# A change to a kernel

A Trainium2 kernel in Tile for eight cores. Each change is traced through the code before it is run; then its result is given, and at the end why.

## The inputs

From the reference program:

~~~python
kernel_name = 'mk_prb_d1_jaxref_r8_29ecdc'
_drawn_inputs = setup_float32
def setup_float32(seed: int=0):
    np.random.seed(seed)
    _w = jnp.asarray
    def _L0_attn_setup():
        import jax, jax.numpy as jnp
        import numpy as np
        B, T, C, H = (2, 256, 128, 16)
        D = C // H
        def _alibi_slopes(n_heads):
            return 2.0 ** (-(8.0 / n_heads) * jnp.arange(1, n_heads + 1, dtype=jnp.float32))
        key = jax.random.key(0)
        k1, k2, k3 = jax.random.split(key, 3)
        return {'x': jax.random.normal(k1, (B, T, C), dtype=jnp.float32), 'w_attn': jax.random.normal(k2, (C, 3 * C), dtype=jnp.float32) * 0.02, 'b_attn': jnp.zeros((3 * C,), dtype=jnp.float32), 'w_proj': jax.random.normal(k3, (C, C), dtype=jnp.float32) * 0.02, 'b_proj': jnp.zeros((C,), dtype=jnp.float32)}
    _L0_attn_in = _L0_attn_setup()
    def _L0_ffn_setup():
        import jax, jax.numpy as jnp
        import numpy as np
        E, H, I = (8, 128, 512)
        B, S = (4, 256)
        key = jax.random.key(0)
        k0, k1, k2, k3 = jax.random.split(key, 4)
        s = 0.02
        return {'hidden_states': jax.random.normal(k0, (B, S, H), dtype=jnp.float32), 'w1': jax.random.normal(k1, (E, H, I), dtype=jnp.float32) * s, 'b1': jnp.zeros((E, I), dtype=jnp.float32), 'w2': jax.random.normal(k2, (E, I, H), dtype=jnp.float32) * s, 'b2': jnp.zeros((E, H), dtype=jnp.float32), 'wr': jax.random.normal(k3, (H, E), dtype=jnp.float32) * s, 'br': jnp.zeros((E,), dtype=jnp.float32)}
    _L0_ffn_in = _L0_ffn_setup()
    _d = {'L0_attn_x': _L0_attn_in['x'], 'L0_attn_w_attn': _L0_attn_in['w_attn'], 'L0_attn_b_attn': _L0_attn_in['b_attn'], 'L0_attn_w_proj': _L0_attn_in['w_proj'], 'L0_attn_b_proj': _L0_attn_in['b_proj'], 'L0_ffn_w1': _L0_ffn_in['w1'], 'L0_ffn_b1': _L0_ffn_in['b1'], 'L0_ffn_w2': _L0_ffn_in['w2'], 'L0_ffn_b2': _L0_ffn_in['b2'], 'L0_ffn_wr': _L0_ffn_in['wr'], 'L0_ffn_br': _L0_ffn_in['br']}
    _x0 = _d['L0_attn_x']
    _d['L0_attn_x'] = jax.random.normal(jax.random.fold_in(jax.random.key(0), 1), (8, 512, 128), dtype=_x0.dtype)
    del _x0
    return _d
def setup_float32(seed=0):
    import zlib
    import numpy as np
    out = dict(_drawn_inputs(seed))
    spreads = {'L0_attn_b_attn': (0.0, 0.382),
     'L0_attn_b_proj': (0.0, 0.1),
     'L0_ffn_b1': (0.0, 0.631),
     'L0_ffn_b2': (0.0, 0.1),
     'L0_ffn_br': (0.0, 0.1)}
    factors = {'L0_attn_w_attn': 3.866}
    for name, (base, spread) in spreads.items():
        noise = np.random.default_rng([zlib.crc32(name.encode()), seed]).standard_normal(out[name].shape)
        drawn = base * np.exp(spread * noise) if base else spread * noise
        out[name] = jnp.asarray(drawn.astype(out[name].dtype))
    for name, factor in factors.items():
        out[name] = (out[name] * factor).astype(out[name].dtype)
    return out
def setup_inputs():
    return {k: jnp.asarray(v).astype(jnp.bfloat16) for k, v in setup_float32(0).items()}
~~~

## The kernel

This version passes the check below.

~~~python
import ml_dtypes
import numpy as np
import concourse.bass as bass
from concourse import mybir
from concourse.replica_groups import (
    PhysicalAddress,
    get_dma_mask_from_physical,
    logical_to_physical_core_id,
)
BF = mybir.dt.bfloat16
F16 = mybir.dt.float16
F32 = mybir.dt.float32
I32 = mybir.dt.int32
U32 = mybir.dt.uint32
AF = mybir.ActivationFunctionType
OP = mybir.AluOpType
AX = mybir.AxisListType
ET = mybir.EngineType
T, C, H, D = 512, 128, 16, 8
E, I = 8, 512
W = 64
ND = 7
NW = E + ND
S = NW * W
SC = float(1.0 / np.sqrt(8.0))
NF = 34
BIG = 1024.0
def input_shard_spec():
    return {"L0_attn_x": (("core_a", "core_b", "hbm"), None, None)}
def _bf(a):
    return np.asarray(a, dtype=np.float32).astype(ml_dtypes.bfloat16)
def _consts():
    p = np.arange(128)
    cb = np.zeros((128, 400), np.float32)
    cb[:, 0:128] = np.eye(128)
    cb[:, 128:256] = p[:, None] < p[None, :]
    cb[:, 256:384] = 1.0
    for h in range(H):
        lim = 71.0 - 32.0 * 2.0 ** (-(8.0 / H) * (h + 1))
        cb[8 * h : 8 * h + 8, 384 + h] = 1000 * SC / lim
    cf = np.zeros((128, 144), np.float32)
    cf[:, 80:144] = (np.arange(8)[None, :] <= np.arange(8)[:, None]).reshape(1, 64)
    cf[:, 0:8] = p[:, None] + 128 * np.arange(8)[None, :]
    cf[:, 8:16] = np.arange(8)[None, :]
    cf[:, 16:24] = 64 * np.arange(8)[None, :]
    cf[:, 24:80] = np.tile(64.0 * (1 + np.arange(7)), 8)[None, :]
    pos = np.arange(T)
    r = np.arange(1, 16)
    feat = np.zeros((NF, T + 2), np.float32)
    feat[0, 0:T] = 1.0
    feat[1, 0:T] = pos - pos % 2
    feat[2, 0:T] = pos % 2
    feat[3:18, 0:T] = pos[None, :] // 32 == r[:, None]
    feat[18:33, 0:T] = -BIG * (pos[None, :] // 32 < r[:, None])
    feat[33, 0:T] = 1.0
    feat[0, T] = 1.0
    feat[33, T + 1] = 1.0
    aug = np.zeros((NF - 1, 2, 4, 4, 32), np.float32)
    for h in range(H):
        g, j = divmod(h, 4)
        s = 2.0 ** (-(8.0 / H) * (h + 1)) * np.sqrt(8.0)
        s1 = float(_bf(s))
        s2 = float(_bf(s - s1))
        s3 = float(_bf(s - s1 - s2))
        for i, v in enumerate((s1, s2, s3)):
            aug[0, 0, g, j, 8 + i] = v
            aug[0, 0, g, j, 11 + i] = v
            aug[1, 1, g, j, 8 + i] = 1.0
            aug[2, 1, g, j, 11 + i] = 1.0
        aug[1, 0, g, j, 14] = -1.0
        aug[0, 1, g, j, 14] = s1
        for i in range(15):
            aug[3 + i, 1, g, j, 15 + i] = 1.0
            aug[18 + i, 0, g, j, 15 + i] = 1.0
    es = np.zeros((8, 512), np.float32)
    for e in range(8):
        es[e, 64 * e : 64 * e + 64] = 1.0
    ft = np.einsum("rap,rt->pat", aug[1:, :, 0].reshape(NF - 2, 2, 128), feat[1 : NF - 1, 0:T])
    return _bf(cb), cf, _bf(feat), _bf(aug.reshape(NF - 1, 1024)), _bf(es), _bf(ft)
def kernel(tc, ins, outs):
    nc = tc.nc
    x = ins["L0_attn_x"]
    out = outs[0]
    cb_n, cf_n, feat_n, aug_n, es_n, ft_n = _consts()
    cb_d = nc.inline_tensor(cb_n, name="c_bf")
    cf_d = nc.inline_tensor(cf_n, name="c_f32")
    feat_d = nc.inline_tensor(feat_n, name="c_feat")
    aug_d = nc.inline_tensor(aug_n, name="c_aug")
    es_d = nc.inline_tensor(es_n, name="c_es")
    ft_d = nc.inline_tensor(ft_n.reshape(128, 1024), name="c_ft")
    mult, add, sub = OP.mult, OP.add, OP.subtract
    tri_of = lambda c: c[:, 80:144].rearrange("p (e i) -> p e i", i=8)
    with (
        tc.sbuf_pool(name="sb", bufs=1) as sb,
        tc.sbuf_pool(name="pp", bufs=8) as pp,
        tc.psum_pool(name="ps", bufs=1) as ps,
        tc.manual_schedule(engines={ET.PE, ET.Activation, ET.DVE}),
    ):
        def t(shape, dt, name):
            return sb.tile(shape, dt, name=name)
        def misc(shape, dt, name):
            return ps.tile(shape, dt, name=name, tag="misc", bufs=2)
        nc.scalar.preload_act_table_set("natural_log_exp_and_others")
        xs = t([128, 4, 128], BF, "xs")
        nc.sync.dma_start(out=xs[:], in_=x[0].rearrange("(p k) c -> p k c", k=4))
        cb = t([128, 400], BF, "cb")
        nc.scalar.dma_start(out=cb[:], in_=cb_d[:, :])
        wa = t([128, 384], BF, "wa")
        nc.sync.dma_start(out=wa[:], in_=ins["L0_attn_w_attn"][:, :])
        wr = t([128, 8], BF, "wr")
        nc.sync.dma_start(out=wr[:], in_=ins["L0_ffn_wr"][:, :])
        ident, ustr, ones = cb[:, 0:128], cb[:, 128:256], cb[:, 256:384]
        lim = cb[:, 384:400]
        wu = t([128, 512], BF, "wu")
        nc.vector.memset(wu[:].bitcast(U32), 0)
        eps = t([128, 1], F32, "eps")
        nc.vector.memset(eps[:], 1e-5)
        augl = t([128, 2, 4, 4, 32], BF, "augl")
        nc.vector.memset(augl[:].rearrange("r a g j d -> r (a g j d)").bitcast(U32), 0)
        feat = t([128, T + 2], BF, "feat")
        nc.vector.memset(feat[:].bitcast(U32), 0)
        nc.scalar.dma_start(out=feat[0:NF], in_=feat_d[:, :])
        nc.scalar.dma_start(
            out=augl[0 : NF - 1].rearrange("r a g j d -> r (a g j d)"), in_=aug_d[:, :]
        )
        ba = ins["L0_attn_b_attn"]
        nc.sync.dma_start(
            out=augl[NF - 1 : NF, :, :, :, 0:8].rearrange("r a g j d -> r (a g j) d"),
            in_=ba[0:256].rearrange("(r n d) -> r n d", r=1, d=8),
        )
        wqk = t([128, 2, 4, 4, 32], BF, "wqk")
        nc.gpsimd.memset(wqk[:].rearrange("p a g j d -> p (a g j d)").bitcast(U32), 0)
        nc.gpsimd.tensor_copy(
            out=wqk[:, :, :, :, 0:8].rearrange("p a g j d -> p (a g j) d"),
            in_=wa[:, 0:256].rearrange("p (n d) -> p n d", d=8),
        )
        bcol = t([128, 3], BF, "bcol")
        nc.sync.dma_start(out=bcol[:], in_=ba[:].rearrange("(a p) -> p a", p=128))
        v = t([128, 4, 16, 32], BF, "v")
        nc.gpsimd.memset(v[:].rearrange("p k h d -> p (k h d)").bitcast(U32), 0)
        nc.gpsimd.memset(v[:].rearrange("p k h d -> p (k h) d")[:, :, 8:9], 1.0)
        cf = t([128, 144], F32, "cf")
        nc.sync.dma_start(out=cf[:], in_=cf_d[:, :])
        iop, io8, e64 = cf[:, 0:8], cf[:, 8:16], cf[:, 16:24]
        thr = cf[:, 24:80].rearrange("p (e i) -> p e i", i=7)
        ft = t([128, 2, T], BF, "ft")
        nc.sync.dma_start(out=ft[:].rearrange("p a t -> p (a t)"), in_=ft_d[:, :])
        brb = t([128, 8], BF, "brb")
        nc.gpsimd.dma_start(out=brb[:], in_=ins["L0_ffn_br"][:].partition_broadcast(128))
        wp = t([128, 128], BF, "wp")
        nc.sync.dma_start(out=wp[:], in_=ins["L0_attn_w_proj"][:, :])
        w1s = t([128, 8, 512], BF, "w1s")
        w2s = t([128, 8, 4, 128], BF, "w2s")
        nc.sync.dma_start(out=w1s[:], in_=ins["L0_ffn_w1"].rearrange("e h i -> h e i"))
        nc.sync.dma_start(
            out=w2s[:], in_=ins["L0_ffn_w2"].rearrange("e (p k) c -> p e k c", k=4)
        )
        e8 = t([128, S], BF, "e8")
        nc.gpsimd.memset(e8[:, 0:512].bitcast(U32), 0)
        nc.gpsimd.dma_start(out=e8[0:8, 0:512], in_=es_d[:, :])
        b1s = t([128, 512], BF, "b1s")
        nc.gpsimd.memset(b1s[:].bitcast(U32), 0)
        nc.gpsimd.dma_start(out=b1s[0:8, :], in_=ins["L0_ffn_b1"][:, :])
        b2s = t([128, 128], BF, "b2s")
        nc.gpsimd.memset(b2s[:].bitcast(U32), 0)
        nc.gpsimd.dma_start(out=b2s[0:8, :], in_=ins["L0_ffn_b2"][:, :])
        bpb = t([128, 128], BF, "bpb")
        nc.gpsimd.dma_start(out=bpb[:], in_=ins["L0_attn_b_proj"][:].partition_broadcast(128))
        iot = t([128, S], F16, "iot")
        nc.gpsimd.iota(
            iot[:], pattern=[[1, S]], base=0, channel_multiplier=0,
            allow_small_or_imprecise_dtypes=True,
        )
        ones16 = t([128, 128], F16, "ones16")
        nc.gpsimd.memset(ones16[:], 1.0)
        id16 = t([128, 128], F16, "id16")
        nc.gpsimd.tensor_copy(out=id16[:], in_=ident)
        xb = t([128, 4, 128], F32, "xb")
        band = t([128, 896], F32, "band")
        nc.gpsimd.memset(band[:], 0.0)
        nc.gpsimd.affine_select(
            out=band[:], in_=band[:], pattern=[[-1, 896]], compare_op=OP.is_ge, fill=-1e30,
            base=384, channel_multiplier=1,
        )
        st = t([128, 4, 6], F32, "st")
        mv = t([128, 4, 2], F32, "mv")
        for k in range(4):
            nc.vector.bn_stats(out=st[:, k, :], in_=xs[:, k, :])
        for k in range(4):
            nc.vector.bn_aggr(out=mv[:, k, :], in_=st[:, k, :])
        lnv = t([128, 4], F32, "lnv")
        rstd = t([128, 4], F32, "rstd")
        def warm(n, tag="misc"):
            wu_ps = ps.tile([128, 512], F32, name="wu_ps", tag=tag, bufs=2)
            for i in range(n):
                nc.tensor.matmul(
                    wu_ps[:], lhsT=wu[:, 0:128], rhs=wu[:], start=True, stop=True
                )
        def aug_mm(dst, a, g):
            nc.tensor.matmul(
                dst, lhsT=augl[:, a, g].rearrange("r j d -> r (j d)"), rhs=feat[:, 0:T],
                start=True, stop=False,
            )
        def w_mm(dst, a, g, rhs, start):
            nc.tensor.matmul(
                dst, lhsT=wqk[:, a, g].rearrange("p j d -> p (j d)"), rhs=rhs,
                start=start, stop=True,
            )
        bc8 = [128, 4, 8]
        m8 = t([128, 4, 8], F32, "m8")
        msk = t([128, 4, 8], BF, "msk")
        gate = t([128, 4], F32, "gate")
        ge = t([128, 4], F32, "ge")
        lg = t(bc8, F32, "lg")
        ix = t(bc8, U32, "ix")
        def route_logits():
            l1 = t(bc8, F32, "l1")
            nc.vector.tensor_tensor(
                out=l1[:], in0=mv[:, :, 0:1].to_broadcast(bc8),
                in1=rt_ps[:, 4:5, :].to_broadcast(bc8), op=mult,
            )
            nc.vector.tensor_tensor(out=l1[:], in0=rt_ps[:, 0:4, :], in1=l1[:], op=sub)
            nc.vector.tensor_tensor(
                out=l1[:], in0=l1[:], in1=rstd[:].unsqueeze(2).to_broadcast(bc8), op=mult
            )
            nc.vector.tensor_tensor(
                out=lg[:], in0=l1[:], in1=brb[:].unsqueeze(1).to_broadcast(bc8), op=add
            )
        def route_max():
            for k in range(4):
                nc.vector.max(out=m8[:, k, :], in_=lg[:, k, :])
            for k in range(4):
                nc.vector.max_index(out=ix[:, k, :], in_max=m8[:, k, :], in_values=lg[:, k, :])
        def route_mask():
            ef = t([128, 4], F32, "ef")
            nc.vector.tensor_copy(out=ef[:], in_=ix[:, :, 0])
            gt = t([128, 4], F32, "gt")
            nc.vector.tensor_tensor(out=gt[:], in0=m8[:, :, 1], in1=m8[:, :, 0], op=sub)
            nc.vector.tensor_tensor(
                out=msk[:], in0=io8.unsqueeze(1).to_broadcast(bc8),
                in1=ef[:].unsqueeze(2).to_broadcast(bc8), op=OP.is_equal,
            )
            nc.scalar.activation(out=ge[:], in_=gt[:], func=AF.Exp)
        def gates():
            nc.vector.tensor_scalar(out=ge[:], in0=ge[:], scalar1=1.0, scalar2=None, op0=add)
            nc.vector.reciprocal(out=gate[:], in_=ge[:])
        babs = t([128, 2], F32, "babs")
        limb = t([128, 16], F32, "limb")
        def bias_bound():
            nc.vector.tensor_reduce(
                out=babs[:], in_=bcol[:, 0:2].unsqueeze(2), axis=AX.X, op=OP.max,
                apply_absolute_value=True,
            )
            nc.vector.tensor_scalar(
                out=limb[:], in0=lim, scalar1=babs[:, 1:2], scalar2=None, op0=mult
            )
        warm(5, "y")
        xT_ps = misc([128, 512], BF, "xT_ps")
        for k in range(4):
            nc.tensor.transpose(xT_ps[:, k * 128 : k * 128 + 128], xs[:, k, :], ident)
        nc.scalar.activation(out=lnv[:], in_=mv[:, :, 1], func=AF.Ln, bias=eps[:])
        nc.scalar.activation(out=rstd[:], in_=lnv[:], func=AF.Exp, scale=-0.5)
        xT = t([128, 512], BF, "xT")
        nc.scalar.activation(out=xT[:], in_=xT_ps[:], func=AF.Copy)
        warm(3, "y")
        rt_ps = misc([128, 5, 8], F32, "rt_ps")
        for k in range(4):
            nc.tensor.matmul(
                rt_ps[:, k, :], lhsT=xT[:, k * 128 : k * 128 + 128], rhs=wr[:],
                start=True, stop=True,
            )
        nc.tensor.matmul(rt_ps[:, 4, :], lhsT=ones, rhs=wr[:], start=True, stop=True)
        pq0 = [ps.tile([128, 512], F32, name=f"pq0{a}", tag="sc", bufs=2) for a in range(2)]
        for a in (1, 0):
            aug_mm(pq0[a][:], a, 0)
        xn = t([128, 4, 128], BF, "xn")
        xnT = t([128, 512], BF, "xnT")
        xn_v = xnT[:].rearrange("p (a k) -> p a k", k=4)
        for h in range(2):
            xnT_ps = ps.tile([128, 2, 128], BF, name="xnT_ps", tag="y" if h else "misc", bufs=2)
            for k in (2 * h, 2 * h + 1):
                nc.vector.tensor_scalar(
                    out=xn[:, k, :], in0=xs[:, k, :], scalar1=mv[:, k, 0:1],
                    scalar2=rstd[:, k : k + 1], op0=sub, op1=mult,
                )
                nc.tensor.transpose(xnT_ps[:, k % 2, :], xn[:, k, :], ident)
            dst, src = xn_v[:, :, 2 * h : 2 * h + 2], xnT_ps[:].rearrange("p k a -> p a k")
            if h == 0:
                nc.scalar.activation(out=dst, in_=src, func=AF.Copy)
            else:
                route_logits()
                bias_bound()
                nc.vector.tensor_copy(out=dst, in_=src)
        route_max()
        ck = [ps.tile([128, 512], F32, name=f"ck{a}", tag="y", bufs=2) for a in range(2)]
        mx = [t([128, 1], F32, f"mx{a}") for a in range(2)]
        qk = t([128, 4, 2, 512], BF, "qk")
        for a in (1, 0):
            nc.tensor.matmul(
                ck[a][:], lhsT=wa[:, a * 128 : a * 128 + 128], rhs=xnT[:], start=True, stop=True
            )
            w_mm(pq0[a][:], a, 0, xnT[:], False)
            nc.scalar.activation(out=qk[:, 0, a], in_=pq0[a][:], func=AF.Copy)
            nc.vector.tensor_reduce(
                out=mx[a][:], in_=ck[a][:], axis=AX.X, op=OP.max, apply_absolute_value=True
            )
        bnr = t([128, 16], BF, "bnr")
        nc.vector.scalar_tensor_tensor(
            out=bnr[:], in0=lim, scalar=mx[1][:], in1=limb[:], op0=mult, op1=add
        )
        bnl = t([128, 1], BF, "bnl")
        nc.vector.tensor_tensor(out=bnl[:], in0=mx[0][:], in1=babs[:, 0:1], op=add)
        col_ps = misc([128, 2, 4, 2], F32, "col_ps")
        for i in range(2):
            for g in range(4):
                for a in range(2):
                    nc.tensor.matmul(
                        col_ps[:, i, g, a : a + 1],
                        lhsT=augl[:, a, g].rearrange("r j d -> r (j d)"),
                        rhs=feat[:, T + i : T + i + 1], start=True, stop=True,
                    )
        cols = t([128, 2, 4, 2], F32, "cols")
        nc.scalar.activation(out=cols[:], in_=col_ps[:], func=AF.Copy)
        route_mask()
        esc = t([128, 1], F32, "esc")
        safe = t([128, 1], F32, "safe")
        xnS = t([128, 512], BF, "xnS")
        col = t([128, 4, 2], F32, "col")
        def bound():
            bnd_ps = misc([128, 16], F32, "bnd_ps")
            nc.tensor.matmul(
                bnd_ps[:], lhsT=bnl[:].to_broadcast([128, 128]), rhs=bnr[:], start=True, stop=True
            )
            junk = t([128, 16], F32, "junk")
            nc.vector.tensor_scalar(
                out=junk[:], in0=bnd_ps[:], scalar1=1.0, scalar2=SC, op0=OP.is_le, op1=mult,
                accum_out=esc[:],
            )
            nc.vector.tensor_scalar(
                out=junk[:], in0=bnd_ps[:], scalar1=1.0, scalar2=1.0, op0=OP.is_le, op1=mult,
                accum_out=safe[:],
            )
            nc.vector.tensor_scalar(
                out=xnS[:], in0=xnT[:], scalar1=safe[:], scalar2=None, op0=mult
            )
            nc.vector.scalar_tensor_tensor(
                out=col[:], in0=cols[:, 1], scalar=safe[:], in1=cols[:, 0], op0=mult, op1=add
            )
        def values():
            vp = misc([128, 4, 128], F32, "vp")
            for k in range(4):
                nc.tensor.matmul(
                    vp[:, k, :], lhsT=xnT[:, k * 128 : k * 128 + 128], rhs=wa[:, 256:384],
                    start=True, stop=True,
                )
            nc.vector.tensor_copy(
                out=v[:, :, :, 0:8], in_=vp[:].rearrange("p k (h d) -> p k h d", d=8)
            )
        def project(g):
            for a in range(2):
                pq = misc([128, 512], F32, "pq")
                w_mm(pq[:], a, g, xnT[:] if a else xnS[:], True)
                nc.vector.scalar_tensor_tensor(
                    out=qk[:, g, a], in0=pq[:], scalar=col[:, g, a : a + 1], in1=ft[:, a],
                    op0=add, op1=add,
                )
        def proj_bias():
            bv_ps = misc([128, 128], F32, "bv_ps")
            nc.tensor.matmul(
                bv_ps[:], lhsT=bcol[:, 2:3].to_broadcast([128, 128]), rhs=wp[:],
                start=True, stop=True,
            )
            bvb = t([128, 128], F32, "bvb")
            nc.vector.tensor_tensor(out=bvb[:], in0=bv_ps[:], in1=bpb[:], op=add)
            nc.gpsimd.tensor_tensor(
                out=xb[:], in0=xs[:], in1=bvb[:].unsqueeze(1).to_broadcast([128, 4, 128]), op=add
            )
        dl = t([128, 8], F32, "dl")
        ewr = t([128, 7], F32, "ewr")
        slot = t([128, 4], F32, "slot")
        w1d = t([128, ND, 512], BF, "w1d")
        w2d = t([128, ND, 512], BF, "w2d")
        rkt = t([128, 5, 8], F32, "rkt")
        def ranks():
            rk = misc([128, 5, 8], F32, "rk")
            nc.tensor.matmul(
                rk[:, 0:4, :], lhsT=ustr, rhs=msk[:], start=True, stop=False, skip_group_check=True
            )
            for k in range(4):
                nc.tensor.matmul(
                    rk[:, k + 1 : 5, :], lhsT=ones,
                    rhs=msk[:, k : k + 1, :].to_broadcast([128, 4 - k, 8]),
                    start=False, stop=(k == 3), skip_group_check=True,
                )
            nc.vector.tensor_copy(out=rkt[:], in_=rk[:])
        def windows():
            cmp = t([128, 8, 7], F32, "cmp")
            nc.vector.tensor_tensor(
                out=cmp[:], in0=rkt[:, 4, :].unsqueeze(2).to_broadcast([128, 8, 7]), in1=thr,
                op=OP.is_gt,
            )
            wend = t([128, 8], F32, "wend")
            ext = t([128, 8], F32, "ext")
            nc.vector.tensor_reduce(out=ext[:], in_=cmp[:], axis=AX.X, op=add)
            cum = t([128, 8, 8], F32, "cum")
            nc.vector.tensor_tensor(
                out=cum[:], in0=ext[:].unsqueeze(1).to_broadcast([128, 8, 8]), in1=tri_of(cf),
                op=mult,
            )
            nc.vector.tensor_reduce(out=wend[:], in_=cum[:], axis=AX.X, op=add)
            ew = t([128, 7, 8], F32, "ew")
            nc.vector.tensor_tensor(
                out=ew[:], in0=wend[:].unsqueeze(1).to_broadcast([128, 7, 8]),
                in1=io8[:, 0:7].unsqueeze(2).to_broadcast([128, 7, 8]), op=OP.is_le,
            )
            nc.vector.tensor_reduce(out=ewr[:], in_=ew[:], axis=AX.X, op=add)
            nc.vector.tensor_scalar(
                out=ewr[:], in0=ewr[:], scalar1=7.0, scalar2=None, op0=OP.min
            )
            ewi = t([128, 7], I32, "ewi")
            nc.vector.tensor_copy(out=ewi[:], in_=ewr[:])
            _, regs = nc.values_load_multi_w_load_instructions(
                ewi[0:1, :], engines=[ET.SP], min_val=0, max_val=7,
                skip_runtime_bounds_check_because="clamped to 0..7 above",
            )
            for w in range(ND):
                nc.sync.dma_start(
                    out=w1d[:, w, :],
                    in_=ins["L0_ffn_w1"][bass.ds(regs[w], 1), :, :].rearrange("e h i -> h (e i)"),
                )
                nc.sync.dma_start(
                    out=w2d[:, w, :],
                    in_=ins["L0_ffn_w2"][bass.ds(regs[w], 1), :, :].rearrange(
                        "e (p k) c -> p (e k c)", k=4
                    ),
                )
            nc.vector.tensor_tensor(out=dl[:], in0=wend[:], in1=ext[:], op=sub)
            nc.vector.tensor_scalar(
                out=dl[:], in0=dl[:], scalar1=64.0, scalar2=448.0, op0=mult, op1=add
            )
            nc.vector.tensor_tensor(out=dl[:], in0=dl[:], in1=e64, op=sub)
            sel = t(bc8, F32, "sel")
            nc.vector.tensor_scalar(
                out=sel[:], in0=rkt[:, 0:4, :], scalar1=64.0, scalar2=None, op0=OP.is_ge
            )
            nc.vector.tensor_tensor(
                out=sel[:], in0=sel[:], in1=dl[:].unsqueeze(1).to_broadcast(bc8), op=mult
            )
            nc.vector.tensor_tensor(
                out=sel[:], in0=sel[:], in1=e64.unsqueeze(1).to_broadcast(bc8), op=add
            )
            nc.vector.tensor_tensor(out=sel[:], in0=rkt[:, 0:4, :], in1=sel[:], op=add)
            nc.vector.tensor_tensor(out=sel[:], in0=sel[:], in1=msk[:], op=mult)
            nc.vector.tensor_reduce(out=slot[:], in_=sel[:], axis=AX.X, op=add)
        def dyn_onehot():
            nc.vector.tensor_scalar(
                out=e8[:, 512:S].rearrange("e (w s) -> e w s", s=64),
                in0=ewr[:].unsqueeze(2).to_broadcast([128, 7, 64]),
                scalar1=iop[:, 0:1], scalar2=None, op0=OP.is_equal,
            )
        pm = t([128, 4, S], BF, "pm")
        dg = t([128, 4, 128], F16, "dg")
        slb = t([128, 512], F16, "slb")
        ptm = t([128, 8, 512], BF, "ptm")
        xg = t([128, S], BF, "xg")
        mT = t([128, 512], BF, "mT")
        def gather_matrix(i):
            lo, hi = ((0, 512), (512, S))[i]
            for k in range(4):
                nc.vector.tensor_scalar(
                    out=pm[:, k, lo:hi], in0=iot[:, lo:hi], scalar1=slot[:, k : k + 1],
                    scalar2=None, op0=OP.is_equal,
                )
        def gather(i):
            lo, hi = ((0, 512), (512, S))[i]
            xg_ps = misc([128, 512], F32, "xg_ps")
            for k in range(4):
                nc.tensor.matmul(
                    xg_ps[:, 0 : hi - lo], lhsT=xn[:, k, :], rhs=pm[:, k, lo:hi],
                    start=(k == 0), stop=(k == 3),
                )
            nc.vector.tensor_copy(out=xg[:, lo:hi], in_=xg_ps[:, 0 : hi - lo])
        def slot_diag():
            for k in range(4):
                nc.vector.tensor_scalar(
                    out=dg[:, k, :], in0=id16[:], scalar1=slot[:, k : k + 1], scalar2=None, op0=mult
                )
        def slots_bc():
            sl_ps = misc([128, 512], F32, "sl_ps")
            nc.tensor.matmul(
                sl_ps[:], lhsT=ones16[:], rhs=dg[:].rearrange("p k c -> p (k c)"),
                start=True, stop=True,
            )
            nc.vector.tensor_copy(out=slb[:], in_=sl_ps[:])
        def scatter_matrix(js):
            for j in js:
                nc.vector.tensor_scalar(
                    out=ptm[:, j, :], in0=slb[:], scalar1=iop[:, j : j + 1], scalar2=None,
                    op0=OP.is_equal,
                )
        def mask_T():
            m_ps = misc([128, 512], BF, "m_ps")
            for k in range(4):
                nc.tensor.transpose(m_ps[0:8, k * 128 : k * 128 + 128], msk[:, k, :], ident)
            nc.vector.memset(mT[:].bitcast(U32), 0)
            nc.vector.tensor_copy(out=mT[0:8, :], in_=m_ps[0:8, :])
        hs = t([128, NW, 4, 64], BF, "hs")
        y2 = t([128, 8, 128], BF, "y2")
        def w1c(w, k):
            src = w1s[:, w, :] if w < E else w1d[:, w - E, :]
            return src[:, k::4]
        def w2c(w, k):
            return w2s[:, w, k, :] if w < E else w2d[:, w - E, k * 128 : k * 128 + 128]
        def up(h_ps, w0, nw):
            per = 512 // (nw * 64)
            for k in range(4):
                nc.tensor.matmul(
                    h_ps[:, k, 0:nw, :], lhsT=b1s[:, k::4],
                    rhs=e8[:, w0 * 64 : (w0 + nw) * 64].rearrange("e (w s) -> e w s", s=64),
                    start=(k % per == 0), stop=False, skip_group_check=True,
                )
            for w in range(w0, w0 + nw):
                for k in range(4):
                    nc.tensor.matmul(
                        h_ps[:, k, w - w0, :], lhsT=w1c(w, k), rhs=xg[:, w * 64 : w * 64 + 64],
                        start=False, stop=True, skip_group_check=True,
                    )
        def act(h_ps, w0, nw):
            nc.scalar.activation(
                out=hs[:, w0 : w0 + nw].rearrange("p w k s -> p k w s"),
                in_=h_ps[:, :, 0:nw, :], func=AF.Gelu,
            )
        def down(w0, nw, tag):
            y2p = ps.tile([128, 2, 128], F32, name="y2p", tag=tag, bufs=2)
            for w in range(w0, w0 + nw, 2):
                for k in range(4):
                    for o, ww in ((0, w), (64, w + 1)):
                        if ww < w0 + nw:
                            nc.tensor.matmul(
                                y2p[o : o + 64, (w - w0) // 2, :], lhsT=hs[:, ww, k, :],
                                rhs=w2c(ww, k), start=(k == 0), stop=(k == 3),
                                skip_group_check=True,
                            )
            j0 = w0 // 2
            if nw % 2 == 0:
                nc.vector.tensor_copy(
                    out=y2[:, j0 : j0 + nw // 2, :], in_=y2p[:, 0 : nw // 2, :]
                )
            else:
                if nw > 1:
                    nc.vector.tensor_copy(
                        out=y2[:, j0 : j0 + nw // 2, :], in_=y2p[:, 0 : nw // 2, :]
                    )
                nc.vector.tensor_copy(
                    out=y2[0:64, j0 + nw // 2, :], in_=y2p[0:64, nw // 2, :]
                )
        def load_flag():
            flag = t([1, 1], I32, "flag")
            nc.vector.tensor_copy(out=flag[:], in_=safe[0:1, :])
            _, regs = nc.values_load_multi_w_load_instructions(
                flag[:], engines=[ET.PE, ET.Activation, ET.DVE], min_val=0, max_val=1,
                skip_runtime_bounds_check_because="the flag is 0 or 1",
            )
            return regs[0]
        def exact_attention():
            for g in range(4):
                qe = t([128, 2, 512], BF, "qe")
                for a in range(2):
                    pe = ps.tile([128, 512], F32, name="pe", tag="y", bufs=2)
                    aug_mm(pe[:], a, g)
                    w_mm(pe[:], a, g, xnT[:], False)
                    nc.vector.tensor_copy(out=qe[:, a], in_=pe[:])
                for qt in range(4):
                    n = qt * 128 + 128
                    ye = ps.tile([128, 128], F32, name="ye", tag="y", bufs=2)
                    for jp in range(2):
                        se = ps.tile([128, 2, 512], F32, name="se", tag="sc", bufs=2)
                        for i in range(2):
                            o = 32 * (2 * jp + i)
                            nc.tensor.matmul(
                                se[:, i, 0:n], lhsT=qe[o : o + 15, 0, qt * 128 : n],
                                rhs=qe[o : o + 15, 1, 0:n], start=True, stop=True,
                            )
                        sf = t([128, 2, 512], F32, "sf")
                        nc.vector.scalar_tensor_tensor(
                            out=sf[:, :, 0:n], in0=se[:, :, 0:n], scalar=SC,
                            in1=band[:, 384 - qt * 128 : 512].unsqueeze(1).to_broadcast([128, 2, n]),
                            op0=mult, op1=add,
                        )
                        top = t([128, 2], F32, "top")
                        nc.vector.tensor_reduce(
                            out=top[:], in_=sf[:, :, 0:n], axis=AX.X, op=OP.max
                        )
                        nc.vector.tensor_tensor(
                            out=sf[:, :, 0:n], in0=sf[:, :, 0:n],
                            in1=top[:].unsqueeze(2).to_broadcast([128, 2, n]), op=sub,
                        )
                        pr_e = t([128, 2, 512], BF, "pr_e")
                        nc.scalar.activation(out=pr_e[:, :, 0:n], in_=sf[:, :, 0:n], func=AF.Exp)
                        tr = ps.tile([128, 2, 4, 128], BF, name="tr", tag="y", bufs=2)
                        for i in range(2):
                            for kb in range(qt + 1):
                                nc.tensor.transpose(
                                    tr[:, i, kb], pr_e[:, i, kb * 128 : kb * 128 + 128], ident
                                )
                        te = t([128, 2, 4, 128], BF, "te")
                        nc.vector.tensor_copy(out=te[:, :, 0 : qt + 1], in_=tr[:, :, 0 : qt + 1])
                        for i in range(2):
                            j = 2 * jp + i
                            for kb in range(qt + 1):
                                nc.tensor.matmul(
                                    ye[32 * j : 32 * j + 32, :], lhsT=v[:, kb, 4 * g + j, :],
                                    rhs=te[:, i, kb], start=(kb == 0), stop=(kb == qt),
                                    skip_group_check=True,
                                )
                    nc.vector.tensor_copy(out=yt[:, g, qt * 128 : n], in_=ye[:])
                if g < 3:
                    normalize(g, "y")
        yt = t([128, 4, 512], BF, "yt")
        yn = t([128, 4, 4, 4, 8], BF, "yn")
        kbs_of = ((0,), (1,), (2, 3))
        def scores(u):
            g, r = divmod(u, 6)
            kbs, jp = kbs_of[r // 2], r % 2
            n = sum((4 - kb) * 128 for kb in kbs)
            s_ps = ps.tile([128, 2, 512], F32, name="s_ps", tag="sc", bufs=2)
            col = 0
            for kb in kbs:
                nn = (4 - kb) * 128
                for i in range(2):
                    o = 32 * (2 * jp + i)
                    nc.tensor.matmul(
                        s_ps[:, i, col : col + nn],
                        lhsT=qk[o : o + 30, g, 1, kb * 128 : kb * 128 + 128],
                        rhs=qk[o : o + 30, g, 0, kb * 128 : 512],
                        start=True, stop=True,
                    )
                col += nn
            if u == 0:
                bound()
            p = pp.tile([128, 2, 512], BF, name="p")
            nc.scalar.activation(
                out=p[:, :, 0:n], in_=s_ps[:, :, 0:n], func=AF.Exp,
                scale=esc[:] if g == 0 else SC,
            )
            if len(kbs) == 1:
                nc.gpsimd.affine_select(
                    out=p[:, :, 0:128], in_=p[:, :, 0:128], pattern=[[0, 2], [1, 128]],
                    compare_op=OP.is_ge, fill=0.0, base=0, channel_multiplier=-1,
                )
            else:
                for c in (0, 256):
                    nc.gpsimd.affine_select(
                        out=p[:, :, c : c + 128], in_=p[:, :, c : c + 128],
                        pattern=[[0, 2], [1, 128]],
                        compare_op=OP.is_ge, fill=0.0, base=0, channel_multiplier=-1,
                    )
            return p
        def pv(n, pts, yp):
            g, r = divmod(n, 3)
            col = 0
            for kb in kbs_of[r]:
                nn = (4 - kb) * 128
                for j in range(4):
                    nc.tensor.matmul(
                        yp[32 * j : 32 * j + 32, kb * 128 : 512],
                        lhsT=v[:, kb, 4 * g + j, :],
                        rhs=pts[j // 2][:, j % 2, col : col + nn],
                        start=(kb == 0), stop=(kb == 3), skip_group_check=True,
                    )
                col += nn
        def unload(g, yp):
            nc.vector.tensor_copy(out=yt[:, g, :], in_=yp[:])
        def normalize(g, tag):
            yq = ps.tile([128, 4, 4, 32], BF, name="yq", tag=tag, bufs=2)
            for k in range(4):
                nc.tensor.transpose(
                    yq[:, k].rearrange("p j d -> p (j d)"), yt[:, g, k * 128 : k * 128 + 128], ident
                )
            rec = t([128, 4, 4, 1], F32, "rec")
            nc.vector.reciprocal(out=rec[:], in_=yq[:, :, :, 8:9])
            nc.vector.tensor_tensor(
                out=yn[:, :, g], in0=yq[:, :, :, 0:8],
                in1=rec[:].to_broadcast([128, 4, 4, 8]), op=mult,
            )
        hA = []
        flags = []
        def early_up(i):
            h = misc([128, 4, 2, 64], F32, "hA")
            up(h, 2 * i, 2)
            hA.append(h)
        fill = {
            (0, 1): [values, ranks, lambda: warm(3)],
            (1, 0): [lambda: project(1)],
            (1, 1): [lambda: warm(2), windows, gates],
            (2, 1): [lambda: pv_of((0, 1)), lambda: flags.append(load_flag()), proj_bias, lambda: warm(1)],
            (3, 1): [lambda: project(2), lambda: gather_matrix(0), slot_diag],
            (4, 1): [lambda: pv_of((2, 3))],
            (5, 1): [slots_bc, lambda: gather(0), lambda: gather_matrix(1)],
            (6, 1): [lambda: pv_of((4, 5))],
            (7, 1): [lambda: project(3), lambda: normalize(0, "misc"), lambda: scatter_matrix(range(0, 2))],
            (8, 1): [lambda: pv_of((6, 7)), lambda: scatter_matrix(range(2, 4))],
            (9, 1): [lambda: gather(1), lambda: normalize(1, "misc"), mask_T, dyn_onehot],
            (10, 1): [lambda: pv_of((8, 9)), lambda: scatter_matrix(range(4, 8))],
            (11, 0): [lambda: early_up(0)],
            (11, 1): [lambda: normalize(2, "misc"), lambda: early_up(1)],
        }
        pts, acc = {}, None
        def pv_of(ns):
            nonlocal acc
            for n in ns:
                g, r = divmod(n, 3)
                if r == 0:
                    acc = ps.tile([128, 512], F32, name="yp", tag="y", bufs=2)
                pv(n, pts.pop(n), acc)
                if r == 2:
                    unload(g, acc)
        for n in range(12):
            pair = []
            for i in range(2):
                pair.append(scores(2 * n + i))
                pts[n] = pair
                for f in fill.get((n, i), ()):
                    f()
        def up_act(w0, nw):
            h = ps.tile([128, 4, 4, 64], F32, name="h_ps", tag="sc", bufs=2)
            up(h, w0, nw)
            act(h, w0, nw)
        def up_act2(w0, nw, tag):
            h = ps.tile([128, 4, 2, 64], F32, name="hA", tag=tag, bufs=2)
            up(h, w0, nw)
            act(h, w0, nw)
        pv_of((10, 11))
        with tc.If(flags[0] == 0):
            exact_attention()
        act(hA[0], 0, 2)
        act(hA[1], 2, 2)
        up_act(4, 4)
        up_act(8, 4)
        down(0, 4, "misc")
        normalize(3, "y")
        up_act2(12, 2, "y")
        down(4, 4, "misc")
        up_act2(14, 1, "y")
        yT_ps = misc([128, 512], BF, "yT_ps")
        for k in range(4):
            nc.tensor.transpose(
                yT_ps[:, k * 128 : k * 128 + 128], yn[:, k].rearrange("p g j d -> p (g j d)"), ident
            )
        yT = t([128, 512], BF, "yT")
        nc.vector.tensor_copy(out=yT[:], in_=yT_ps[:])
        mo = ps.tile([128, 4, 128], F32, name="mo", tag="sc", bufs=2)
        for k in range(4):
            nc.tensor.matmul(
                mo[:, k, :], lhsT=mT[:, k * 128 : k * 128 + 128], rhs=b2s[:],
                start=(k == 0), stop=False, skip_group_check=True,
            )
        def scatter(js):
            for k in range(4):
                for j in js:
                    np_ = 128 if j < 7 else 64
                    nc.tensor.matmul(
                        mo[:, k, :], lhsT=ptm[0:np_, j, k * 128 : k * 128 + 128],
                        rhs=y2[0:np_, j, :], start=False, stop=(j == 7), skip_group_check=True,
                    )
        scatter((0, 1))
        down(8, 4, "misc")
        pr = ps.tile([128, 4, 128], F32, name="pr", tag="y", bufs=2)
        for k in range(4):
            nc.tensor.matmul(pr[:, k, :], lhsT=yT[:, k::4], rhs=wp[:], start=True, stop=True)
        xa = t([128, 4, 128], F32, "xa")
        nc.vector.tensor_tensor(out=xa[:], in0=pr[:], in1=xb[:], op=add)
        scatter((2, 3))
        down(12, 3, "misc")
        scatter((4, 5))
        scatter((6, 7))
        mine = t([128, 4, 128], BF, "mine")
        for k in range(4):
            nc.vector.scalar_tensor_tensor(
                out=mine[:, k, :], in0=mo[:, k, :], scalar=gate[:, k : k + 1], in1=xa[:, k, :],
                op0=mult, op1=add,
            )
        every = t([128, 8, 512], BF, "every")
        nc.gpsimd.memset(every[:].rearrange("p r f -> p (r f)").bitcast(U32), 0)
        with tc.collective(replica_groups=[list(range(8))], shared_outs=[every[:]], sems=2) as cc:
            for arm in tc.SwitchCoreId([ET.Pool]):
                base = arm.logical - arm.logical % 8
                phys = [logical_to_physical_core_id(base + r, arm.node_id_4) for r in range(8)]
                root = PhysicalAddress.from_phys(phys[0])
                rank = arm.logical % 8
                for i in range(2):
                    cc.remote_dma(
                        every[:, rank, i * 256 : i * 256 + 256],
                        mine[:, 2 * i : 2 * i + 2].rearrange("p k c -> p (k c)"),
                        remote_sem=cc.sems[i], pid=root.pnc, routing_id=root.rid,
                        dma_engine_mask=get_dma_mask_from_physical(phys[rank], phys[0]),
                    )
                if rank == 0:
                    total = sum(
                        get_dma_mask_from_physical(q, phys[0]).bit_count() for q in phys
                    )
                    for i in range(2):
                        cc.wait_inc(cc.sems[i], total, acquire=[every[:, :, i * 256 : i * 256 + 256]])
        ov = out[:, :, :].rearrange("b (p k) c -> p b (k c)", k=4)
        for i in range(2):
            nc.sync.dma_start(
                out=ov[:, :, i * 256 : i * 256 + 256], in_=every[:, :, i * 256 : i * 256 + 256]
            )
~~~

## The check

Each version is built for the chip and then run in the instruction-level simulator with its race detector on. The run must end, and the outputs must be finite and agree with the reference within bounds. A version can fail by a data race, a semaphore race, a deadlock, NaN or inf, wrong values, a read of memory that it has not written, or a refusal by the build. The simulator fills memory that was never written with NaN and refuses most reads of bytes that still belong to an earlier tile. Tile gives a tile its slot at its first write; tiles of one tag take their slots in the order in which the code first writes them, while other ready work may be reordered; a deadlock over slots is found when the kernel is built.

## Change 1, to the kernel above

~~~diff
--- before.py
+++ after.py
@@ -554,6 +554,23 @@
                 nc.vector.tensor_copy(
                     out=y2[0:64, j0 + nw // 2, :], in_=y2p[0:64, nw // 2, :]
                 )
+        yt = t([128, 4, 512], BF, "yt")
+        yn = t([128, 4, 4, 4, 8], BF, "yn")
+        yT = t([128, 512], BF, "yT")
+        xa = t([128, 4, 128], F32, "xa")
+        def transpose_y(tag):
+            yT_ps = ps.tile([128, 512], BF, name="yT_ps", tag=tag, bufs=2)
+            for k in range(4):
+                nc.tensor.transpose(
+                    yT_ps[:, k * 128 : k * 128 + 128], yn[:, k].rearrange("p g j d -> p (g j d)"),
+                    ident,
+                )
+            nc.vector.tensor_copy(out=yT[:], in_=yT_ps[:])
+        def project_out(tag):
+            pr = ps.tile([128, 4, 128], F32, name="pr", tag=tag, bufs=2)
+            for k in range(4):
+                nc.tensor.matmul(pr[:, k, :], lhsT=yT[:, k::4], rhs=wp[:], start=True, stop=True)
+            nc.vector.tensor_tensor(out=xa[:], in0=pr[:], in1=xb[:], op=add)
         def load_flag():
             flag = t([1, 1], I32, "flag")
             nc.vector.tensor_copy(out=flag[:], in_=safe[0:1, :])
@@ -614,10 +631,9 @@
                                     skip_group_check=True,
                                 )
                     nc.vector.tensor_copy(out=yt[:, g, qt * 128 : n], in_=ye[:])
-                if g < 3:
-                    normalize(g, "y")
-        yt = t([128, 4, 512], BF, "yt")
-        yn = t([128, 4, 4, 4, 8], BF, "yn")
+                normalize(g, "y")
+            transpose_y("y")
+            project_out("y")
         kbs_of = ((0,), (1,), (2, 3))
         def scores(u):
             g, r = divmod(u, 6)
@@ -731,8 +747,6 @@
             up(h, w0, nw)
             act(h, w0, nw)
         pv_of((10, 11))
-        with tc.If(flags[0] == 0):
-            exact_attention()
         act(hA[0], 0, 2)
         act(hA[1], 2, 2)
         up_act(4, 4)
@@ -742,14 +756,8 @@
         up_act2(12, 2, "y")
         down(4, 4, "misc")
         up_act2(14, 1, "y")
-        yT_ps = misc([128, 512], BF, "yT_ps")
-        for k in range(4):
-            nc.tensor.transpose(
-                yT_ps[:, k * 128 : k * 128 + 128], yn[:, k].rearrange("p g j d -> p (g j d)"), ident
-            )
-        yT = t([128, 512], BF, "yT")
-        nc.vector.tensor_copy(out=yT[:], in_=yT_ps[:])
-        mo = ps.tile([128, 4, 128], F32, name="mo", tag="sc", bufs=2)
+        transpose_y("misc")
+        mo = ps.tile([128, 4, 128], F32, name="mo", tag="misc", bufs=2)
         for k in range(4):
             nc.tensor.matmul(
                 mo[:, k, :], lhsT=mT[:, k * 128 : k * 128 + 128], rhs=b2s[:],
@@ -764,16 +772,14 @@
                         rhs=y2[0:np_, j, :], start=False, stop=(j == 7), skip_group_check=True,
                     )
         scatter((0, 1))
-        down(8, 4, "misc")
-        pr = ps.tile([128, 4, 128], F32, name="pr", tag="y", bufs=2)
-        for k in range(4):
-            nc.tensor.matmul(pr[:, k, :], lhsT=yT[:, k::4], rhs=wp[:], start=True, stop=True)
-        xa = t([128, 4, 128], F32, "xa")
-        nc.vector.tensor_tensor(out=xa[:], in0=pr[:], in1=xb[:], op=add)
+        down(8, 4, "sc")
+        project_out("y")
         scatter((2, 3))
-        down(12, 3, "misc")
+        down(12, 3, "sc")
         scatter((4, 5))
         scatter((6, 7))
+        with tc.If(flags[0] == 0):
+            exact_attention()
         mine = t([128, 4, 128], BF, "mine")
         for k in range(4):
             nc.vector.scalar_tensor_tensor(
~~~

### Trace

1. The hunks, in order.
- Hunk 1: `yt`, `yn`, `yT`, `xa` are created before `load_flag`; new helpers `transpose_y(tag)` (PSUM `yT_ps`, writes `yT`) and `project_out(tag)` (PSUM `pr`, writes `xa`).
- Hunk 2: `exact_attention` normalizes all four groups, then calls `transpose_y("y")` and `project_out("y")`; the old `yt`, `yn` lines go.
- Hunk 3: the `tc.If` after `pv_of((10, 11))` goes.
- Hunk 4: the inline transpose becomes `transpose_y("misc")`; `mo` moves from tag `sc` to `misc`.
- Hunk 5: `down(8, 4)` and `down(12, 3)` move from `misc` to `sc`; `project_out("y")` replaces inline `pr`/`xa`; the `tc.If` now stands after `scatter((6, 7))`, before `mine`.

2. Names. `exact_attention` closes over `normalize`, `transpose_y`, `project_out`, `yt`, `yn`. `normalize` is defined later than `exact_attention`, but the call comes at the very end, so every name is bound. `wp`, `xb` and `ident` are in scope. `yT` and `xa` are each created once, with their own tag, and `every`, `mine` have other tags. The SBUF set is the same as before.

3. Is the branch taken? `lim` is `1000 * SC / lim`, about 354/60 ≈ 6 per unit. Weights have scale 0.02·3.866 ≈ 0.077, so q and k entries have deviation about 0.077·11.3 ≈ 0.87 and maxima around 3. The bound per head is about 8·9·6 ≈ 400, far above 1.0. `junk` is 0 and `accum_out` with `op1=mult` leaves `safe` = 0 and `esc` = 0. So the If body very likely runs, and the exact result must reach the output.

4. Does it? Inside the If, `yt` is rewritten for g = 0..3 and `normalize(g, "y")` rewrites every `yn[:, :, g]`. `transpose_y` rewrites all of `yT` and `project_out` all of `xa`. `mine` reads `xa[:, k, :]` afterwards. Before the change g = 3 was normalized outside by `normalize(3, "y")`; now `if g < 3` is gone, so it is covered inside. Nothing but `mine` uses attention downstream, and routing reads `rt_ps`, not attention. Values agree with the old route.

5. Does the discarded path now produce NaN or inf? `normalize(3, "y")` formerly saw exact `yt`; now it sees fast `yt` for g = 3 with `safe` = 0. `xnS` is 0 and `col` equals `cols[:, 0]`, so q holds only position features. The k part is finite and the first eight q features are 0, so the score is the position bias. On the diagonal it is about 0, exp is about 1, and the row sum in column 8 (`v[..., 8:9]` is 1.0) is at least about 1. Slopes of g = 3 are 2^-6.5 to 2^-8, so 511 positions give no overflow. The reciprocal is finite, and so are `yT` and `xa`. Closed.

6. PSUM space. `misc` has 2 slots of one bank, `y` 2 of one bank, `sc` 2 of two banks: 8 banks. `mo` is 4·128·4 = 2048 bytes, one bank, and fits `misc`. `y2p` is 1024 bytes in a 4 KiB `sc` slot. `yT_ps` is 1024 bytes and `pr` 2048 bytes, both fitting `y`. The total does not move.

7. Can the If take the bank of the live `mo`? `mo` is written before the If and read by `mine` after it. Tags inside: `pe`, `ye`, `tr`, `yq`, `yT_ps`, `pr` use `y`; `se` uses `sc`. None is `misc`. After `mo` no tile of tag `misc` is written, since both later `down` calls use `sc`. So `mo` holds its slot undisturbed.

8. Slots by hand, `misc`: `hA[0]` in A, `hA[1]` in B, `down(0)` A after the Gelu, `down(4)` B, `yT_ps` A after the copy of `down(0)`, `mo` B after the copy of `down(4)`. Each release precedes on PE's path. `sc`: `h_ps(4)`, `h_ps(8)`, then `y2p(8)` in the slot of `h_ps(4)`, `y2p(12)` in that of `h_ps(8)`, then `se`. `act` readers were issued earlier and wait only on `up`. `y`: `yq(3)`, `hA(12)`, `hA(14)`, `pr`, then `pe`, `pe`, `tr`, `ye`, `tr`. Within a query tile `ye` is first written after the first `tr`; it keeps one slot while the next `tr` takes the other, whose reader `te` is done. At the tail, `yq`, `yT_ps`, `pr` rotate after `ye` is copied. No cycle.

9. Accumulation bits. `mo` uses `start=(k == 0)` on its first matmul only; later columns find clear bits and overwrite, then add. The Trainium skill's PSUM page says `first_mm` clears one whole bank over the written quadrants; other tiles live in other banks, so the open group is untouched. All `mo` matmuls precede the If. `y2p` reopens groups only after the previous `w` pair has ended.

10. Does the If touch an engine without the flag? `load_flag` loads PE, Activation and DVE. New body work is `nc.tensor.transpose`, `nc.tensor.matmul`, `nc.vector.tensor_copy`, `nc.vector.tensor_tensor`: PE and DVE only. `xb` comes from GpSimd, but the unconditional `project_out("y")` already reads it on DVE. `tensor_tensor` has one PSUM input, `pr`, and SBUF `xb`. Legal.

11. Are double writes of `yT` and `xa` ordered? Outer `pr` matmuls read `yT` on PE before the inner copy on DVE rewrites it; these are tracked tiles and the dependence is recorded. `xa` is written twice on DVE and read there. `mine` then feeds the remote DMA. Each has a recorded edge.

12. Activation tables: Exp in the If now follows Gelu. The Trainium skill's ScalarE page says a back-end pass puts a load before every activation needing one, and the tables page says loads are placed per block. No activation follows the If, so no state leaks on either arm.

13. Operands of the body at the late site: `xnT`, `augl`, `feat`, `wqk`, `v`, `band` have single tags and no later writer. `safe` and the flag register are not rewritten on those engines.

14. Weighing: no fault was found. The riskiest access is `mine` reading `mo` across the If; it closes with `tag="misc"` on `mo` against only `y` and `sc` inside. The forecast is a pass, with residual doubt over the table switch in the branch.

Verdict before the run: it passes the check (chance of passing: 87 in 100).

### Result

The version passed the check.

## Why change 1 passed

A near version deadlocked:

~~~text
concourse.bass_interp.DeadlockException: Deadlock detected!
Tile se_964 (needed by I-953, BassTileConditionalBlock from kernel.py::781) is waiting for a slot of tag 'sc' of pool 'ps' (bufs=2); only 1 of that tag's slots is held (by mo_877), but this control-flow block can't start until as many are free as its body uses.
If the tiles on a line above must be live at the same time, raise bufs= for their tag or give some of them another tag.
Core 0, ins I-1803, InstTensorScalarPtr from kernel.py::785 deadlocked waiting for instruction I-1801, InstTensorTensor from kernel.py::573 to complete in instruction I-1803
[cut]
~~~

From that version to this one:

~~~diff
--- before.py
+++ after.py
@@ -758,5 +758,5 @@
         up_act2(14, 1, "y")
         transpose_y("misc")
-        mo = ps.tile([128, 4, 128], F32, name="mo", tag="sc", bufs=2)
+        mo = ps.tile([128, 4, 128], F32, name="mo", tag="misc", bufs=2)
         for k in range(4):
             nc.tensor.matmul(
@@ -773,8 +773,8 @@
                     )
         scatter((0, 1))
-        down(8, 4, "misc")
+        down(8, 4, "sc")
         project_out("y")
         scatter((2, 3))
-        down(12, 3, "misc")
+        down(12, 3, "sc")
         scatter((4, 5))
         scatter((6, 7))
~~~

The place that could most easily have broken is `mo`. It is filled before the branch by the bias matmuls and every `scatter`, and is read only after it, by `mine`, which also reads `xa`. The body of `exact_attention` rewrites `xa` through `project_out("y")`.

So a slot held by `mo` cannot be freed until the branch has ended. The rule comes from the message: the block "can't start until as many are free as its body uses". In PSUM the body uses tag `sc` (`se`) and tag `y` (`pe`, `ye`, `tr`, `yq`, `yT_ps`, `pr`), with `bufs=2` each.

The near version had `tag="sc"` on `mo`. There `se_964` waited for the slot held by `mo_877`, while `mine`, likely I-1803, waited for I-1801, likely the body's write of `xa`. That closes a cycle.

Here `mo` has `tag="misc"`, a tag the body never uses. The two later `down` calls use `sc`, and their `y2p` tiles are released by the `nc.vector.tensor_copy` into `y2` before the branch. The last outer `pr` is released by the outer `xa` add, and the `hA` tile of `up_act2(14, 1, "y")` by its Gelu. Both PSUM tags of the body can therefore be entirely free when it starts.

The exact result still arrives, because the body normalizes all four groups and rewrites `yT` and `xa` before `mine`.

On a chip. No chip run of this version is shown, and a pass in the simulator leaves that open.

The trace in hindsight. The forecast was right. Step 7 decided it: `mo` carries `misc`, which the body does not use. It argued from the bank being overwritten, though, and step 8 followed the body's slots tile by tile; the rule that the whole block waits for its slots is missing.

False in step 2: `exact_attention` does not itself name `yn`; it reaches `yn` only through `normalize` and `transpose_y`. The names are bound all the same.

False in step 8: "Each release precedes on PE's path". The `hA` tiles are released by `nc.scalar.activation`, the `y2p` and `yT_ps` tiles by `nc.vector.tensor_copy`. Its `misc` list also omits `yq` of `normalize(2, "misc")` between `hA[0]` and `hA[1]`; the slots still come out as A and B.

False in step 10: the list of new body work omits `nc.vector.reciprocal` from `normalize(3, "y")`. It is on DVE, so the finding stands.

The pass shows no harm from the table switch in this run; whether the simulator models table loads is not shown.

To carry over. When a conditional block is moved later, list the tiles written before it and read after it that its body does not use, and check that they leave as many slots of each tag free as the block's body uses. The message shows that the block waits for all the slots its body uses before it starts.
